# A change to a kernel

A Trainium2 kernel in raw Bass. Each change is traced through the code before it is run; then its result is given, and at the end why.

## The inputs

From the reference program:

~~~python
kernel_name = 'mk_decoder_preln_d1_seqx_r2_3ebc81'
~~~

The reference program's inputs, by name, type and shape:

~~~text
x: float32 [4, 2048, 512]
ctx_1024: float32 [4, 77, 512]
L0_attn_log_dt: float32 [64]
L0_attn_log_Lambda_real: float32 [64]
L0_attn_Lambda_imag: float32 [64]
L0_attn_V: complex64 [64, 64]
L0_attn_Vinv: complex64 [64, 64]
L0_xattn_Wq: float32 [512, 512]
L0_xattn_Wk: float32 [512, 512]
L0_xattn_Wv: float32 [512, 512]
L0_xattn_Wo: float32 [512, 512]
L0_ffn_W_exp: float32 [512, 2048]
L0_ffn_b_exp: float32 [2048]
L0_ffn_up_weights: float32 [11, 1024, 2, 2]
L0_ffn_up_bias: float32 [2048]
L0_ffn_down_weights: float32 [11, 1024, 2, 2]
L0_ffn_W_con: float32 [2048, 512]
L0_ffn_b_con: float32 [512]
L0_ffn_down_bias: float32 [512]
~~~

## The kernel

This version passes the check below. Parts that the changes do not touch are left out, as marked.

~~~python
import concourse.bass as bass
from concourse import mybir
from contextlib import ExitStack
import math
def decoder_layer(nc, x, ctxT, log_dt, log_re, lam_im, vt, vinv, wqT, wkT, wvT, woT, wexpT, bexp, upbias,
                  lo_up, lo_dn, hi_up, hi_dn, wcon, bcon, dbias, ident_in, out):
    F32, F32R, I32 = mybir.dt.float32, mybir.dt.float32r, mybir.dt.int32
    ALU = mybir.AluOpType
    ACT = mybir.ActivationFunctionType
    AX = mybir.AxisListType
    P = 128
    NB, S, D = x.shape
# ... lines 13 to 28 left out
    MC = HID // P
# ... lines 30 to 35 left out
    T = GT // P
    NG = NB * S // GT
# ... lines 38 to 60 left out
    PROD, HC, HW = 7, MC // 2, D // 2
    UNITS = HC * PROD
# ... lines 63 to 174 left out
    wc_s = prep.put("wc_s", [P, PROD, HW], F32)
    wc_h = prep.put("wc_h", [P, PROD, HW], F32R)
# ... lines 177 to 185 left out
    assert len(spots) >= 2 * PROD
# ... lines 187 to 192 left out
    before = spots[-1] + 8 * GT
# ... lines 194 to 206 left out
    for at in spots[2 * PROD:]:
# ... lines 208 to 214 left out
    with ExitStack() as ctx:
# ... lines 216 to 243 left out
        x1_loaded, x2_stored = sem("x1_loaded"), sem("x2_stored")
# ... lines 245 to 248 left out
        xn2_ready = sem("xn2_ready")
        pre_pe, pre_hi, pre_lo = sem("pre_pe"), sem("pre_hi"), sem("pre_lo")
        pe_slot, act_hi, dve_slot = sem("pe_slot"), sem("act_hi"), sem("dve_slot")
        s_done, top_ready, max_step, e_ready = sem("s_done"), sem("top_ready"), sem("max_step"), sem("e_ready")
        exp_ps, exp_done = sem("exp_ps"), sem("exp_done")
        sum_step, rinv_ready, p_ready = sem("sum_step"), sem("rinv_ready"), sem("p_ready")
        wc_loaded, wc_step, wc_ready = sem("wc_loaded"), sem("wc_step"), sem("wc_ready")
        wc_hi, wc_lo, wc_stored = sem("wc_hi"), sem("wc_lo"), sem("wc_stored")
# ... lines 257 to 259 left out
        xn3_ready, x3_pe, x3_raw, x3_mix = sem("xn3_ready"), sem("x3_pe"), sem("x3_raw"), sem("x3_mix")
# ... lines 261 to 275 left out
        A11, S2, A12, S3, S1, A22, S4 = range(PROD)
        B11, T2, B21, T3, T1, T4, B22 = range(PROD)
        Q11, Q12, Q21, Q22 = range(4)
        SPLIT_ORDER = (B11, T3, T2, B21, B22, T4, T1)
        MIX_BEFORE = {B11: 0, B21: 0, B22: 0, T3: 1, T2: 2, T4: 3, T1: 4}
        X_SOURCE = {B11: 0, T2: 0, T1: 0, T3: 1, T4: 1, B21: 2, B22: 3}
# ... lines 282 to 292 left out
        up_unit = lambda p, c, j: unit(p, PROD * c + j)
# ... lines 294 to 298 left out
        mixed = lambda p, c, o: 2 * HC * p + 2 * c + (1 if o == T3 else 2)
        split = lambda p, e: UNITS * p + e + 1
        x_split = lambda p, o: PROD * p + SPLIT_ORDER.index(o) + 1
# ... lines 302 to 366 left out
        def _(sp):
# ... lines 368 to 456 left out
            def store_x2(g):
                sp.wait_ge(dve_slot, SLOTS * g + O_SLOT[3] + 1)
                sp.dma_start(x2_g[g - 2], x1[:, (g + 2) % 4, :, :]).then_inc(x2_stored, 16)
                sp.wait_ge(x2_stored, (g - 1) * 16)
            def turn(g):
                sp.wait_ge(x1_loaded, g * 16 + 32)
                store_x2(g)
                sp.dma_start(x1[:, (g + 2) % 4, :, :], x1_ld[g + 2]).then_inc(x1_loaded, 16)
            def load_wc(n):
                for j in range(4):
                    sp.wait_ge(fold_stored[j], 16 * 2)
                after(sp, wc_stored, 32 * n)
                d, c = (wu_d, n) if n < HC else (wd_d, n - HC)
                first, second = (wc_s[:, 0:3:2], wc_s[:, 3:6:2]) if n < HC else (wc_s[:, 0:4:3], wc_s[:, 2:6:3])
                for to, m in ((first, c), (second, c + HC)):
                    sp.dma_start(to, d[m].rearrange("p (a n) -> p a n", a=2)).then_inc(wc_loaded, 16)
            def store_wc(n):
                sp.wait_ge(wc_lo, 2 * n + 2)
                if n < HC:
                    to = wup_d[:, PROD * n:PROD * (n + 1)]
                else:
                    to = wdn_d.rearrange("p (j k) h n -> p j k h n", k=HC)[:, :, n - HC]
                sp.dma_start(to[:, :, 0], raw(wc_h[:, :, :])).then_inc(wc_stored, 16)
                sp.dma_start(to[:, :, 1], wc_s[:, :, :]).then_inc(wc_stored, 16)
            load_wc(0)
            store_wc(0)
            load_wc(1)
            for g in range(2, NG - 2):
                b = g // GB
                turn(g)
                store_wc(g - 1)
                load_wc(g)
                if b and g % GB == 0:
                    if b < NB - 1:
                        sp.wait_ge(s_done, T * g)
                        load_k(b + 1)
                    sp.wait_ge(pe_slot, SLOTS * g + V_SLOT[-1] + 1)
                    load_v(b)
            def load_x2(g):
                sp.dma_start(X[:, g % 2 * T:(g % 2 + 1) * T, :], x2_g[g]).then_inc(x2_loaded[g % 2], 16)
            def load_ring(n):
                p, b = divmod(n, UNITS)
                d, b = (wup_d, b) if b < UNITS // 2 else (wdn_d, b - UNITS // 2)
                if n >= RING:
                    sp.wait_ge(unit_done, WB * (n - RING) + WB)
                sp.dma_start(raw(ring[:, n % RING]), d[:, WB * b:WB * (b + 1)]).then_inc(w_loaded[n % RING], 16)
            store_x2(NG - 2)
            sp.wait_ge(pe_slot, SLOTS * (NG - 1))
            load_x2(0)
            load_x2(1)
            store_wc(NG - 3)
            load_wc(NG - 2)
            store_x2(NG - 1)
# ... lines 510 to 520 stand in the diff
            def store_out(p):
                for i in range(2):
                    sp.wait_ge(dn_sum, dn_summed(p, DN_11))
                    sp.wait_ge(x_added, 2 * p + 2)
                    sp.wait_ge(xr_ready, 2 * p + i + 1)
                    if i:
                        sp.wait_ge(x_last, p + 1)
                    sp.dma_start(out_g[2 * p + i], X[:, i * T:(i + 1) * T, :]).then_inc(out_stored, 16)
            for p in range(NP):
                for b in range(UNITS):
                    if UNITS * p + b + RING < UNITS * NP:
                        load_ring(UNITS * p + b + RING)
                    if b == 6 and p:
                        store_out(p - 1)
                    if b == 10 and p < NP - 1:
                        sp.wait_ge(out_stored, 32 * p) if p else None
                        load_x2(2 * p + 2)
                        load_x2(2 * p + 3)
                    if b == UNITS // 2 + 11:
                        sp.wait_ge(x3_pe, 8 * min(p + 2, NP))
                        for i in range(2):
                            sp.dma_start(X[:, i * T:(i + 1) * T, :], x2_g[2 * p + i]).then_inc(xr_loaded, 16)
            store_out(NP - 1)
            sp.wait_ge(out_stored, 32 * NP)
        @block.gpsimd
        def _(pool):
            nc.gpsimd.memset(rh[:, :].bitcast(F32), 0.0)
            nc.gpsimd.memset(rl[:, :].bitcast(F32), 0.0).then_inc(r_zero, 1)
            link = Link(pool, lo_step)
            def paths(w, up, loaded, ready):
                pool.wait_ge(loaded, 16)
                for s in range(1, LOS):
                    n = 2 ** s
                    old, new = w[:, lo_at[s - 1]:lo_at[s]], w[:, lo_at[s]:lo_at[s + 1]]
                    if up:
                        new = new.rearrange("p (c o l) -> p c o l", o=2, l=n)
                        old = old.rearrange("p (c l) -> p c l", l=n).unsqueeze(2).broadcast_to([P, MC, 2, n])
                    else:
                        new = new.rearrange("p (h o) -> p h o", o=2)
                        old = old.unsqueeze(2).broadcast_to([P, MC * n, 2])
                    ins = nc.gpsimd.tensor_tensor(new, new, old, ALU.mult)
                    if s < LOS - 1:
                        link(ins)
                    else:
                        ins.then_inc(ready, 1)
            paths(wgu, True, lo_loaded[0], tup_ready)
            nc.gpsimd.memset(mhalf[:, :], -0.5).then_inc(half_ready, 1)
            def rsqrt(n, read, count):
                after(pool, read, count)
                pool.wait_ge(half_ready, 1)
                pool.wait_ge(ln_var, n + 1)
                nc.gpsimd.tensor_tensor(rstd[:, :], var_e[:, :], mhalf[:, :], ALU.pow).then_inc(ln_pow, 1)
                pool.wait_ge(ln_pow, n + 1)
                nc.gpsimd.tensor_tensor(nmr[:, :], nmean[:, :], rstd[:, :], ALU.mult).then_inc(ln_ready, 1)
            rsqrt(0, xn1_ready, 0)
            paths(wgd, False, lo_loaded[1], tdn_ready)
            rsqrt(1, xn1_ready, T)
            def body(g, m, i, more, ahead):
                md = HIS - 1 - m
                yd_parts(pool, g)
                after(pool, dn_b, 2 * g)
                after(pool, dn_a, 2 * g)
                pool.wait_ge(hiw_loaded, 32)
                ca, cb, q = pair(md, i, 1)
                nc.gpsimd.tensor_tensor(td[:, 1, 1, :], yd[:, cb, :],
                                        hiw[:, 1, md, q, 2:3].broadcast_to([P, D]), ALU.mult).then_inc(dn_p[1], 1)
                for p in dn_p:
                    pool.wait_ge(p, g + 1)
                pool.wait_ge(dn_q, 2 * g + 2)
                if ahead:
                    rsqrt(g + 2, xn1_ready, T * (g + 2))
                for d in range(2):
                    ca, cb, q = pair(md, i, d)
                    nc.gpsimd.tensor_tensor(yd[:, ca, :], td[:, d, 0, :], td[:, d, 1, :], ALU.add).then_inc(dn_a, 1)
                for d in range(2 if more else 1):
                    ca, cb, q = pair(m, i, d)
                    for o, c in ((0, ca), (1, cb)):
                        pool.wait_ge(up_mul, 8 * g + 4 * d + 4)
                        pool.wait_ge(bup_back, 1)
                        nc.gpsimd.tensor_tensor(xu[:, c, 0:XW], tu[:, d, 2 * o, 0:XW], tu[:, d, 2 * o + 1, 0:XW],
                                                ALU.add).then_inc(up_add, 1)
            s5_loop(pool, body)
            rsqrt(NG, xn1_ready, T * NG)
            pool.wait_ge(fold_pe, MC)
            nc.gpsimd.memset(vh[:, :, :].bitcast(F32), 0.0)
            nc.gpsimd.memset(vl[:, :, :].bitcast(F32), 0.0)
            for e in es:
                z = nc.gpsimd.memset(e[:, :, CK:CKP], 0.0)
            z.then_inc(v_zero, 1)
            pool.wait_ge(fold_pe, 2 * MC)
            pool.wait_ge(upb_ready, 1)
            for b in range(2):
                nc.gpsimd.memset(kh[:, b].bitcast(F32), 0.0)
                nc.gpsimd.memset(kl[:, b].bitcast(F32), 0.0).then_inc(k_zero, 1)
            pool.wait_ge(v_zero, 1)
            def norm(g, has):
                if not has(0):
                    return
                if has(1):
                    rsqrt(NG + 1 + g, xn2_ready, g + 1)
                if g == 0:
                    for j in (2, 3):
                        pool.wait_ge(fold_stored[j], 16 * 2)
                    nc.gpsimd.memset(pt2[:, :, :].bitcast(F32), 0.0).then_inc(p_zero, 1)
                for t in range(T):
                    pool.wait_ge(rinv_ready, T * g + t + 1)
                    e = es[t % 2][:, :, 0:CK].rearrange("p f (h k) -> p f h k", k=L)
                    r = rinv[:, t % 2, :].rearrange("p (f h) -> p f h", f=KC)
# ... lines 629 to 637 stand in the diff
            pool.wait_ge(ob_ready, 1)
            def bias(p, i):
                pool.wait_ge(xr_loaded, 32 * p + 32)
                for t in range(T):
                    x = tt(X[:, i * T + t, :], X[:, i * T + t, :], ob[:, :], ALU.add)
                x.then_inc(xr_ready, 1)
            def add_x(p, out, u, i, n):
                pool.wait_ge(dn_sum, dn_summed(p, n))
                pool.wait_ge(xr_loaded, 32 * p + 32)
                if p == NP - 1:
                    pool.wait_ge(xr_ready, 2 * p + i + 1)
                cols = slice(0, HW) if out == 0 else slice(HW, D)
                for t in range(T):
                    x = X[:, i * T + t, cols]
                    ins = tt(x, x, U[:, u + t // 2, t % 2 * HW:(t % 2 + 1) * HW], ALU.add)
                ins.then_inc(x_added, 1)
            for p in range(NP):
                if p < NP - 1:
                    for i in range(2):
                        rsqrt(2 * NG + 2 * p + 2 + i, xn3_ready, 2 * p + 2 + i)
                else:
                    bias(p, 0)
                    bias(p, 1)
                add_x(p, 1, 2, 1, DN_22)
                add_x(p, 1, 2, 0, DN_21)
                if p < NP - 1:
                    pool.wait_ge(x_added, 2 * p + 2)
                    bias(p, 0)
                    pool.wait_ge(x_last, p + 1)
                    bias(p, 1)
        @block.scalar
        def _(act):
            A = nc.scalar.activation
            col = lambda k: sm[:, k:k + 1]
            act.wait_ge(s5_dve, 1)
            A(col(13), col(12), ACT.Sin)
            A(col(14), col(12), ACT.Sin, scale=0.5).then_inc(s5_act, 1)
            def apply_tile(xs, xn, t):
                return A(xn[:, t, :], xs[:, t, :], ACT.Identity, bias=nmr[:, t:t + 1], scale=rstd[:, t:t + 1])
            def apply(xs, xn, ready):
                for t in range(T):
                    ins = apply_tile(xs, xn, t)
                ins.then_inc(ready, 1)
            def apply1(g):
                act.wait_ge(ln_ready, g + 1)
                after(act, t1_done, KC * g)
                for t in range(T):
                    pairs = xn1[:, t // 2 * 2 * D:(t // 2 + 1) * 2 * D].rearrange("p (b t n) -> p t b n", t=2, n=HS)
                    A(pairs[:, t % 2], xa[:, g % 4, t, :].rearrange("p (b n) -> p b n", n=HS), ACT.Identity,
                      bias=nmr[:, t:t + 1], scale=rstd[:, t:t + 1]).then_inc(xn1_ready, 1)
            def hi1_piece(g, c):
                act.wait_ge(t1_done, KC * g + c + 1)
                A(xt1h[:, g % 2, c, :], ps[:, c, :], ACT.Copy).then_inc(hi1_done, 1)
# ... lines 691 to 744 left out
            def apply2(g):
                act.wait_ge(ln_ready, NG + g + 1)
                apply(x1[:, g % 4], xn2, xn2_ready)
# ... lines 748 to 764 left out
                if c == 1:
                    apply2(1)
            def apply3(g):
                act.wait_ge(ln_ready, 2 * NG + g + 1)
                xs = X[:, g % 2 * T:(g % 2 + 1) * T]
                apply(xs, xs, xn3_ready)
            def raw_x(p, i, bank):
                act.wait_ge(x3_pe, 8 * p + i + 1)
                if p:
                    act.wait_ge(t1_mixed, HC * (p - 1) + i + 1)
                A(rawx[:, i // 2, i % 2, :], ps[:, bank, :], ACT.Copy).then_inc(x3_raw, 1)
            def hi_x3(p, o):
                act.wait_ge(x3_raw, 8 * p + 8)
                after(act, x3_mix, 4 * p + MIX_BEFORE[o])
                A(xth[o][:, :, :], rawx[:, X_SOURCE[o]], ACT.Copy).then_inc(x3_hi, 1)
            def high_weights(n):
                act.wait_ge(wc_ready, n + 1)
                A(wc_h[:, :, :], wc_s[:, :, :], ACT.Copy).then_inc(wc_hi, 1)
            def load_table(func):
                act.wait_ge(half_ready, 1)
                A(unused[:, :], mhalf[:, 0:1], func)
            load_table(ACT.Exp)
            his = Slots(act_hi, HI_SLOTS)
            def attn_act(g, has):
                his.start()
                def hi(out, n):
                    act.wait_ge(pe_slot, SLOTS * g + n + 1)
                    bank = ps[:, 4 + n % 4, :]
                    if len(out.shape) == 3:
                        bank = bank[0:out.shape[0]].rearrange("p (j n) -> p j n", j=4)
                    his.done(A(out, bank, ACT.Copy), hi_slot(n))
                def hi_p(t, d):
                    if has(d):
                        for q, part in ((0, pth[:, 0:KC]), (1, pth[:, KC:2 * KC]), (2, pt2[0:KT])):
                            hi(part[:, :, t * P:(t + 1) * P], P_SLOT[t] + q)
                def hi_x(c):
                    if has(1):
                        hi(xt2h[:, c, :], X_SLOT[c])
                def hi_v(f):
                    if has(-1):
                        hi(aoh[:, f, :], V_SLOT[f])
                def hi_q(o):
                    if has(1):
                        hi(qh[:, o, :], Q_SLOT + o)
                def exp(t):
                    if has(0):
                        act.wait_ge(top_ready, T * g + t + 1)
                        for h in range(HB, HPC):
                            for f in range(KC):
                                at, j = h * KC + f, f * HPC + h
                                e = A(es[t % 2][:, f, h * L:(h + 1) * L], ps[:, h, f * LP:f * LP + L], ACT.Exp,
                                      bias=rmax[:, t % 2, at:at + 1], accum_out=rsum[:, t % 2, j:j + 1])
                        e.then_inc(exp_ps, 1)
# ... lines 818 to 848 stand in the diff
                        act.wait_ge(fold_stored[j], 16 * 2)
                    act.wait_ge(p_zero, 1)
                hi_p(0, 0)
                hi_x(2)
                exp(2)
                hi_x(3)
                hi_p(1, 0)
                exp(3)
                for o in range(KC):
                    hi_q(o)
                if isinstance(g, int) and g == 0:
                    act.wait_ge(wo_loaded, 16)
                    A(woh[:, :, :], wo_raw[:, :, :], ACT.Copy).then_inc(wo_hi, 1)
            attn_loop(act, attn_act)
            def gelu(p, c, q, i, chunk, src=None):
                if p == 0 and c == HC - 2 and i == 0:
                    act.wait_ge(x2_stored, 16 * NG)
                dst = G[q][c][:, :]
                A(dst, dst if src is None else src, ACT.Gelu, bias=up_b[:, chunk:chunk + 1]).then_inc(gelu_done, 1)
            def hi_g(p, e):
                o, c = divmod(e, HC)
                if o in (B11, B21, B22):
                    act.wait_ge(gelu_done, gelued(p, c, {B11: GELU_11, B21: GELU_21, B22: GELU_22}[o]))
                    src = G[{B11: Q11, B21: Q21, B22: Q22}[o]][c][:, :]
                elif o in (T2, T3):
                    act.wait_ge(mix_done, mixed(p, c, o))
                    src = G[Q12][c][:, :] if o == T3 else rawx[:, c // 2, c % 2, :]
                else:
                    act.wait_ge(t1_mixed if o == T1 else t4_mixed, HC * p + c + 1)
                    src = G[Q11 if o == T1 else Q21][c][:, :]
                if e >= GR:
                    act.wait_ge(unit_done, dn_unit(p, e - GR))
                elif p:
                    act.wait_ge(unit_done, unit(p, -1))
                A(gh[e % GR][:, :], src, ACT.Copy).then_inc(g_hi, 1)
            for p in range(NP):
                more = p < NP - 1
                for c in range(HC):
                    act.wait_ge(unit_done, up_unit(p, c, A11))
                    if c >= 2:
                        act.wait_ge(up_sum, summed(p, c - 2, SUM_12))
                    elif c:
                        after(act, x_last, p)
                    else:
                        after(act, x_added, 2 * p)
                    A(U[:, 2 - 2 * (c % 2)], ps[:, 4 * (c % 2) + UP_BANK[A11], :], ACT.Copy).then_inc(first_copied, 1)
                    act.wait_ge(unit_done, up_unit(p, c, A12))
                    gelu(p, c, Q11, GELU_11, c, ps[:, 4 * (c % 2) + UP_BANK[A12], :])
                    if c == HC - 1:
                        for e in range(GR):
                            hi_g(p, e)
                    if more and c == 6:
                        apply3(2 * p + 2)
# ... lines 902 to 907 left out
                for e in range(GR, UNITS):
                    hi_g(p, e)
                    if more and e == GR:
                        apply3(2 * p + 3)
# ... lines 912 to 916 left out
                    if more and 0 <= i < 8:
                        raw_x(p + 1, i, 6 + i % 2)
                    if more and e in X_HI_AT:
                        hi_x3(p + 1, SPLIT_ORDER[X_HI_AT.index(e)])
        @block.vector
        def _(dve):
# ... lines 923 to 1100 left out
            def stats3(g):
                dve.wait_ge(x2_loaded[g % 2], 16 * (g // 2) + 16)
                stats(2 * NG + g, X[:, g % 2 * T:(g % 2 + 1) * T])
# ... lines 1104 to 1112 left out
            def low_weights(n, part):
                dve.wait_ge(wc_hi, n + 1)
                ops = slice(0, 4) if part == 0 else slice(4, PROD)
                sub(wc_s[:, ops], wc_s[:, ops], wc_h[:, ops]).then_inc(wc_lo, 1)
            def mix_x(p, i):
                rx = lambda o, a, b, op: V.tensor_tensor(rawx[:, o], rawx[:, a], rawx[:, b], op).then_inc(x3_mix, 1)
                dve.wait_ge(x3_raw, 8 * p + 8)
                if i == 0:
                    rx(1, 3, 1, ALU.subtract)
                    return
                dve.wait_ge(x3_mix, 4 * p + i)
                dve.wait_ge(x3_lo, x_split(p, (B11, T3, T2)[i - 1]))
                if i == 1:
                    rx(0, 1, 0, ALU.add)
                elif i == 2:
                    rx(1, 0, 2, ALU.subtract)
                else:
                    rx(0, 3, 0, ALU.subtract)
            def split_first(a, b):
                for o in SPLIT_ORDER[a:b]:
                    if MIX_BEFORE[o]:
                        mix_x(0, MIX_BEFORE[o] - 1)
                    lo_x3(0, o)
            def lo_x3(p, o):
                dve.wait_ge(x3_hi, x_split(p, o))
                sub(xtl[o][:, :, :], rawx[:, X_SOURCE[o]], xth[o][:, :, :]).then_inc(x3_lo, 1)
            los = Slots(dve_slot, SLOTS)
            def attn_dve(g, has):
                los.start()
                def lo(out, hi, n):
                    dve.wait_ge(act_hi, HI_SLOTS * g + hi_slot(n) + 1)
                    bank = ps[:, 4 + n % 4, :]
                    if len(out.shape) == 3:
                        bank = bank[0:out.shape[0]].rearrange("p (j n) -> p j n", j=4)
                    los.done(sub(out, bank, hi), n)
                def lo_p(t, d):
                    if has(d):
                        for q, part, high in ((0, ptl[:, 0:KC], pth[:, 0:KC]), (1, ptl[:, KC:2 * KC], pth[:, KC:2 * KC]),
                                              (2, pt2[KB:KB + KT], pt2[0:KT])):
                            tok = slice(t * P, (t + 1) * P)
                            lo(part[:, :, tok], high[:, :, tok], P_SLOT[t] + q)
                def lo_x(c):
                    if has(1):
                        lo(xt2l[:, c, :], xt2h[:, c, :], X_SLOT[c])
                def lo_v(f):
                    if has(-1):
                        lo(aol[:, f, :], aoh[:, f, :], V_SLOT[f])
                def lo_q(o):
                    if has(1):
                        lo(ql[:, o, :], qh[:, o, :], Q_SLOT + o)
                def residual(t, d):
                    if has(d):
                        dve.wait_ge(pe_slot, SLOTS * g + O_SLOT[t] + 1)
                        xs = x1[:, (g + d + 4) % 4, t, :]
                        los.done(V.tensor_tensor(xs, xs, ps[:, 4 + O_SLOT[t] % 4, :], ALU.add), O_SLOT[t])
                def shift(t):
                    if not has(0):
                        return
                    n = T * g + t
                    sc = ps[:, 0:HPC, 0:KC * LP].rearrange("p h (f k) -> p h f k", k=LP)[:, :, :, 0:L]
                    mx = rmax[:, t % 2, :].rearrange("p (h f) -> p h f", f=KC)
                    dve.wait_ge(s_done, n + 1)
                    V.tensor_reduce(mx[:, HB:], sc[:, HB:], AX.X, ALU.max, negate=True).then_inc(top_ready, 1)
                    V.tensor_reduce(mx[:, 0:HB], sc[:, 0:HB], AX.X, ALU.max).then_inc(max_step, 1)
                    dve.wait_ge(max_step, n + 1)
                    V.tensor_tensor(es[t % 2][:, :, 0:HB * L].rearrange("p f (h k) -> p h f k", k=L), sc[:, 0:HB],
                                    mx[:, 0:HB].unsqueeze(3).broadcast_to([P, HB, KC, L]), ALU.subtract).then_inc(e_ready, 1)
                def sums(t):
                    if not has(0):
                        return
                    n = T * g + t
                    dve.wait_ge(exp_done, n + 1)
                    V.tensor_reduce(rsum[:, t % 2, :].rearrange("p (f h) -> p f h", f=KC)[:, :, 0:HB],
                                    es[t % 2][:, :, 0:HB * L].rearrange("p f (h k) -> p f h k", k=L), AX.X, ALU.add).then_inc(sum_step, 1)
                    dve.wait_ge(sum_step, n + 1)
                    dve.wait_ge(exp_ps, n + 1)
                    V.reciprocal(rinv[:, t % 2, :], rsum[:, t % 2, :]).then_inc(rinv_ready, 1)
                lo_p(2, -1)
# ... lines 1191 to 1212 stand in the diff
                lo_v(3)
# ... lines 1214 to 1219 stand in the diff
                    dve.wait_ge(p_zero, 1)
                lo_p(0, 0)
                shift(2)
                lo_x(2)
                residual(0, -1)
# ... lines 1225 to 1234 stand in the diff
                if 1 <= g < NG:
                    low_weights(g - 1, 0)
                sums(3)
                if 1 <= g < NG:
                    low_weights(g - 1, 1)
                if has(2):
                    spread2(g + 2, range(0, 2))
                lo_q(1)
                if has(2):
                    spread2(g + 2, range(2, T))
                lo_q(2)
                lo_q(3)
                if isinstance(g, int) and g == 0:
                    dve.wait_ge(wo_hi, 1)
                    sub(wol[:, :, :], wo_raw[:, :, :], woh[:, :, :]).then_inc(wo_lo, 1)
            attn_loop(dve, attn_dve)
            add = lambda o, a, b: V.tensor_tensor(o, a, b, ALU.add)
            def lo_g(p, e):
                o, c = divmod(e, HC)
                src = {B11: G[Q11], B21: G[Q21], B22: G[Q22], T3: G[Q12], T1: G[Q11], T4: G[Q21]}
                src = rawx[:, c // 2, c % 2, :] if o == T2 else src[o][c][:, :]
                dve.wait_ge(g_hi, split(p, e))
                sub(gl[e % GR][:, :], src, gh[e % GR][:, :]).then_inc(g_lo, 1)
            def dn_add(p, i):
                two = lambda b: ps[:, b:b + 2, :]
                dve.wait_ge(unit_done, dn_unit(p, HC * {DN_U2: S2, DN_U3: S3, DN_22: S1, DN_11: A12, DN_21: A22, DN_12: S4}[i] + HC - 1))
                u2, u3 = U[:, 0:2], U[:, 2:4]
                if i == DN_U2:
                    dve.wait_ge(first_copied, copied(p, HC))
                    ins = add(u2, two(DN_BANK[S2]), u2)
                elif i == DN_U3:
                    dve.wait_ge(dn_sum, dn_summed(p, DN_U2))
                    ins = add(u3, two(DN_BANK[S3]), u2)
                elif i == DN_22:
                    dve.wait_ge(dn_sum, dn_summed(p, DN_U3))
                    ins = add(u3, two(DN_BANK[S1]), u3)
                elif i == DN_11:
                    dve.wait_ge(xr_loaded, 32 * p + 32)
                    if p == NP - 1:
                        dve.wait_ge(xr_ready, 2 * p + 1)
                    xs = X[:, 0:T, 0:HW]
                    ins = add(xs, xs, two(DN_BANK[A12]).rearrange("p a (t n) -> p (a t) n", n=HW))
                elif i == DN_21:
                    dve.wait_ge(x_added, 2 * p + 1)
                    ins = add(u3, two(DN_BANK[A22]), u2)
                else:
                    dve.wait_ge(dn_sum, dn_summed(p, DN_21))
                    add(u2, two(DN_BANK[S4]), u2).then_inc(dn_sum, 1)
                    dve.wait_ge(dn_sum, dn_summed(p, DN_12))
                    if p == NP - 1:
                        dve.wait_ge(xr_ready, 2 * p + 2)
                    xs = X[:, T:2 * T, 0:HW]
                    add(xs, xs, u2.rearrange("p a (t n) -> p (a t) n", n=HW)).then_inc(x_last, 1)
                    return
                ins.then_inc(dn_sum, 1)
            def mix_g(p, c):
                dve.wait_ge(gelu_done, gelued(p, c, GELU_12))
                V.tensor_tensor(G[Q12][c][:, :], G[Q22][c][:, :], G[Q12][c][:, :], ALU.subtract).then_inc(mix_done, 1)
                dve.wait_ge(mix_done, mixed(p, c, T3))
                add(rawx[:, c // 2, c % 2, :], G[Q12][c][:, :], G[Q11][c][:, :]).then_inc(mix_done, 1)
            def mix_t1(p, c):
                dve.wait_ge(mix_done, mixed(p, c, T2))
                dve.wait_ge(g_lo, split(p, c))
                V.tensor_tensor(G[Q11][c][:, :], G[Q22][c][:, :], rawx[:, c // 2, c % 2, :], ALU.subtract).then_inc(t1_mixed, 1)
            def mix_t4(p, c, i):
                if i == 0:
                    dve.wait_ge(g_lo, split(p, HC * B21 + c))
# ... lines 1302 to 1306 left out
            for p in range(NP):
                more = p < NP - 1
                for c in range(HC):
                    b = lambda j: ps[:, 4 * (c % 2) + UP_BANK[j], :]
                    u2, u3 = U[:, 2 - 2 * (c % 2)], U[:, 3 - 2 * (c % 2)]
                    if p == 0 and c == HC - 2:
                        dve.wait_ge(x2_stored, 16 * NG)
                        dve.wait_ge(ob_ready, 1)
                    if c == 0:
                        dve.wait_ge(x2_stored, 16 * (NG - 2))
# ... lines 1317 to 1348 left out
                for e in range(1, UNITS):
# ... lines 1350 to 1354 left out
                    if HC * B21 + 1 <= e < HC * B21 + 1 + HC:
                        mix_t4(p, e - HC * B21 - 1, 0)
                    if HC * B21 + 3 <= e < HC * B21 + 3 + HC:
                        mix_t4(p, e - HC * B21 - 3, 1)
                    if more and e in X_MIX_AT:
                        mix_x(p + 1, X_MIX_AT.index(e))
                    if more and e in X_LO_AT:
                        lo_x3(p + 1, SPLIT_ORDER[X_LO_AT.index(e)])
# ... lines 1363 to 1365 left out
        def _(pe):
# ... lines 1367 to 1468 left out
            pe.wait_ge(xn2_ready, 1)
# ... lines 1470 to 1485 left out
            def turn3(p, i, bank):
                pe.wait_ge(xn3_ready, 2 * p + 2)
                grp, f = i // 2 % 2, i // 4 * 2 + i % 2
                for t in range(T):
                    mm = pe.transpose(ps[:, bank, t * P:(t + 1) * P], X[:, grp * T + t, f * P:(f + 1) * P], ident[:, :])
                mm.then_inc(x3_pe, 1)
            slots = Slots(pe_slot, SLOTS)
            def attn_pe(g, has):
# ... lines 1494 to 1502 left out
                def scores(t):
                    if not has(0):
                        return
                    if t == 0:
                        if isinstance(g, int) and g == 0:
                            pe.wait_ge(pre_lo, 2 * KC)
                        else:
                            pe.wait_ge(dve_slot, SLOTS * g)
                        pe.wait_ge(k_loaded, (g // GB + 1) * 32)
                    after(pe, e_ready, T * g + t)
                    after(pe, exp_ps, T * g + t)
                    tok = slice(t * P, (t + 1) * P)
                    b = (g // GB) % 2
                    for f in range(KC):
                        cols = slice(f * LP, (f + 1) * LP)
                        for i, (q, k) in enumerate(((qh, kh), (qh, kl), (ql, kh))):
                            for h in range(HPC):
                                at = slice(h * HD, (h + 1) * HD)
                                mm = pe.matmul(ps[:, h, cols], q[at, f, tok], k[at, b, f, :], start=(i == 0), stop=(i == 2))
                    mm.then_inc(s_done, 1)
                def turn_p(t, d):
                    if not has(d):
                        return
                    pe.wait_ge(p_ready, T * g + T * d + t + 1)
                    for q in range(3):
                        b = bank(P_SLOT[t] + q)
                        for j in range(4):
                            keys = es[t % 2][:, j, q * P:min(q * P + P, CKP)]
                            mm = pe.transpose(b[0:keys.shape[1], j * P:(j + 1) * P], keys, ident[:, :])
                        slots.done(mm, P_SLOT[t] + q)
                def turn_x(c):
                    if not has(1):
                        return
                    if c == 0:
                        pe.wait_ge(xn2_ready, g + 2)
                    slots.done(turn2(bank(X_SLOT[c]), c), X_SLOT[c])
                def values(f):
                    if not has(-1):
                        return
                    if f == 0:
                        pe.wait_ge(dve_slot, SLOTS * g + P_SLOT[3] + 3)
                        pe.wait_ge(v_loaded, (g + GB - 1) // GB * 16 * 2 * len(pieces))
                    b = bank(V_SLOT[f])
                    passes = [(c, v, pt[:, KC * c + f, :]) for c in (1, 0) for v, pt in ((vh, pth), (vh, ptl), (vl, pth))]
                    passes[3:3] = [(2, v, pt2[:, f, :]) for v in (vh, vl)]
                    passes.append(passes.pop(1))
                    for i, (c, v, pt) in enumerate(passes):
                        mm = pe.matmul(b[0:VW[c]], v[:, f, V_AT[c]:V_AT[c + 1]], pt,
                                       start=(i == 0), stop=(i == len(passes) - 1))
                    slots.done(mm, V_SLOT[f])
                def project(t, d):
                    if not has(d):
                        return
                    if t == 0:
                        pe.wait_ge(dve_slot, SLOTS * g + V_SLOT[-1] + 1)
                        pe.wait_ge(wo_lo, 1)
# ... lines 1559 to 1567 stand in the diff
                if not start:
                    scores(1)
                values(0)
                turn_x(0)
                values(1)
                turn_x(1)
                if start:
# ... lines 1575 to 1594 stand in the diff
                if has(1):
                    pe.wait_ge(dve_slot, SLOTS * g + X_SLOT[3] + 1)
                    for o in range(KC):
                        slots.done(query(bank(Q_SLOT + o), o), Q_SLOT + o)
            attn_loop(pe, attn_pe)
            def weights(p, n):
                b = n // WB
                if n % WB == 0:
                    pe.wait_ge(w_loaded[b % RING], 16 * ((UNITS * p + b) // RING + 1))
                w = ring[:, b % RING, n % WB]
                return w[:, 0], w[:, 1]
            def up(p, c, j):
                wh, wl = weights(p, PROD * c + j)
                if c == 0:
                    pe.wait_ge(x3_lo, x_split(p, j))
                if j == A12:
                    pe.wait_ge(first_copied, copied(p, c))
                elif j == A22:
                    pe.wait_ge(up_sum, summed(p, c, SUM_U3))
                elif j == S4:
                    pe.wait_ge(up_sum, summed(p, c, SUM_22))
                elif c >= 2:
                    if j == A11:
                        pe.wait_ge(gelu_done, gelued(p, c - 2, GELU_11))
                    else:
                        pe.wait_ge(up_sum, summed(p, c - 2, {S2: SUM_U2, S3: SUM_21, S1: SUM_12}[j]))
                elif p == 0:
                    if c == 0:
                        pe.wait_ge(x3_raw, 8)
                    else:
                        pe.wait_ge(dve_slot, SLOTS * (NG + 1) + O_SLOT[3] + 1)
                elif c == 0:
                    pe.wait_ge(dn_sum, dn_summed(p - 1, DN_11 if j in (A11, S2) else DN_12))
                elif j in (A11, S2):
                    pe.wait_ge(dn_sum, dn_summed(p - 1, DN_21))
                else:
                    pe.wait_ge(x3_raw, 8 * p + 8)
                bank = ps[:, 4 * (c % 2) + UP_BANK[j], :]
                split3(pe, bank, [(wh[:, k * P:(k + 1) * P], wl[:, k * P:(k + 1) * P], xth[j][:, k, :], xtl[j][:, k, :]) for k in range(2)],
                       first=j in (A11, S2, S3, S1), go_on=True).then_inc(unit_done, 1)
            def down(p, e):
                j, c = divmod(e, HC)
                wh, wl = weights(p, UNITS + e)
                if c == 0:
                    if j == A11:
                        pe.wait_ge(gelu_done, gelued(p, HC - 2, GELU_11))
                        pe.wait_ge(up_sum, summed(p, HC - 2, SUM_U2))
                    elif j == S2:
                        pe.wait_ge(up_sum, summed(p, HC - 2, SUM_12))
                    elif j == S3:
                        pe.wait_ge(gelu_done, gelued(p, HC - 1, GELU_11))
                    elif j == A12:
                        pe.wait_ge(first_copied, copied(p, HC))
# ... lines 1648 to 1660 left out
            for p in range(NP):
                for c in range(HC):
                    for j in range(PROD):
                        up(p, c, j)
                for e in range(UNITS):
                    down(p, e)
                    i = e - TURN_AT
                    if p < NP - 1 and 0 <= i < 8:
                        if i < 2:
                            pe.wait_ge(up_sum, summed(p, HC - 1, SUM_12))
                        else:
                            pe.wait_ge(x3_raw, 8 * (p + 1) + i - 1)
                        turn3(p + 1, i, 6 + i % 2)
# ... lines 1674 to 1735 left out
~~~

## The check

Each version is built for the chip and then run in the instruction-level simulator with its race detector on. The run must end, and the outputs must be finite and agree with the reference within bounds. A version can fail by a data race, a semaphore race, a deadlock, NaN or inf, wrong values, a read of memory that it has not written, or a refusal by the build. The simulator fills memory that was never written with NaN and refuses most reads of bytes that still belong to an earlier tile.

## Change 1, to the kernel above

~~~diff
--- before.py
+++ after.py
@@ -510,11 +510,11 @@
             store_wc(NG - 2)
             load_wc(NG - 1)
             store_x2(NG)
-            store_wc(NG - 1)
-            sp.wait_ge(wc_stored, 32 * NG)
             sp.wait_ge(pe_slot, SLOTS * NG + V_SLOT[-1] + 1)
             for n in range(RING):
                 load_ring(n)
+            store_wc(NG - 1)
+            sp.wait_ge(wc_stored, 32 * NG)
             store_x2(NG + 1)
             sp.dma_start(ob[:, :], bcon).then_inc(ob_loaded, 16)
             sp.dma_start(ob2[:, :], dbias).then_inc(ob_loaded, 16)
@@ -629,9 +629,11 @@
                     for f in range(KC):
                         mul = nc.gpsimd.tensor_tensor(e[:, f], e[:, f], r[:, f].unsqueeze(2).broadcast_to([P, HPC, L]), ALU.mult)
                     mul.then_inc(p_ready, 1)
+                    if g == NG - 1 and t == 0:
+                        rsqrt(2 * NG, xn2_ready, NG)
+                    if g == NG - 1 and t == 1:
+                        rsqrt(2 * NG + 1, xn3_ready, 1)
             attn_loop(pool, norm)
-            rsqrt(2 * NG, xn2_ready, NG)
-            rsqrt(2 * NG + 1, xn3_ready, 1)
             tt = nc.gpsimd.tensor_tensor
             pool.wait_ge(ob_loaded, 32)
             tt(ob[:, :], ob[:, :], ob2[:, :], ALU.add).then_inc(ob_ready, 1)
@@ -818,31 +820,41 @@
                         act.wait_ge(e_ready, T * g + t + 1)
                         e = es[t % 2][:, :, 0:HB * L]
                         A(e, e, ACT.Exp).then_inc(exp_done, 1)
+                if g == NG:
+                    for i in range(4):
+                        raw_x(0, i, i)
                 hi_p(2, -1)
+                if g == NG:
+                    for i in range(4, 8):
+                        raw_x(0, i, i - 4)
                 hi_p(3, -1)
                 exp(0)
                 if has(1) and not (isinstance(g, int) and g == 0):
                     apply2(g + 1)
                 if g == NG:
                     load_table(ACT.Gelu)
-                    apply3(0)
+                    act.wait_ge(x2_stored, 16 * (NG - 2))
+                    hi_x3(0, B11)
+                    hi_x3(0, T3)
                 hi_v(0)
                 hi_x(0)
                 if g == NG:
-                    apply3(1)
+                    hi_x3(0, T2)
                 exp(1)
                 hi_v(1)
+                if g == NG - 1:
+                    apply3(0)
                 hi_x(1)
                 hi_v(2)
                 hi_v(3)
                 if 1 <= g <= NG:
                     high_weights(g - 1)
+                if g == NG - 1:
+                    apply3(1)
                 if g == NG:
-                    for i in range(8):
-                        raw_x(0, i, i % 4)
-                    act.wait_ge(x2_stored, 16 * (NG - 2))
+                    hi_x3(0, B21)
                     act.wait_ge(wc_stored, 32 * NG)
-                    for o in SPLIT_ORDER:
+                    for o in SPLIT_ORDER[4:]:
                         hi_x3(0, o)
                 if isinstance(g, int) and g == 0:
                     for j in range(4):
@@ -1191,22 +1203,22 @@
                 if has(1) and not (isinstance(g, int) and g == 0):
                     moments2(g + 1)
                 residual(2, -2)
-                if g == NG:
-                    stats3(0)
                 shift(0)
                 lo_p(3, -1)
                 sums(0)
                 residual(3, -2)
+                if g == NG - 1:
+                    stats3(0)
                 if g == NG:
-                    stats3(1)
-                if g == NG + 1:
-                    split_first(5, PROD)
+                    split_first(0, 2)
                 shift(1)
                 lo_v(0)
                 lo_x(0)
                 if 1 <= g <= NG:
                     mix_weights(g - 1)
                 sums(1)
+                if g == NG - 1:
+                    stats3(1)
                 lo_v(1)
                 lo_x(1)
                 lo_v(2)
@@ -1214,6 +1226,7 @@
                 if g == NG:
                     low_weights(g - 1, 0)
                     low_weights(g - 1, 1)
+                    split_first(2, 3)
                 if isinstance(g, int) and g == 0:
                     for j in range(4):
                         dve.wait_ge(fold_stored[j], 16 * 2)
@@ -1225,10 +1238,12 @@
                 sums(2)
                 lo_x(3)
                 if g == NG:
-                    split_first(0, 3)
+                    split_first(3, 4)
                 residual(1, -1)
                 if g == NG:
-                    split_first(3, 5)
+                    split_first(4, 5)
+                if g == NG + 1:
+                    split_first(5, PROD)
                 lo_p(1, 0)
                 shift(3)
                 lo_q(0)
@@ -1559,9 +1574,18 @@
                     tok = slice(t * P, (t + 1) * P)
                     slots.done(split3(pe, bank(O_SLOT[t]), [(aoh[:, f, tok], aol[:, f, tok], woh[:, f, :], wol[:, f, :])
                                                             for f in range(KC)]), O_SLOT[t])
+                if g == NG:
+                    pe.wait_ge(e_ready, T * NG)
+                    pe.wait_ge(exp_ps, T * NG)
+                    for i in range(4):
+                        turn3(0, i, i)
                 turn_p(2, -1)
                 project(2, -2)
                 scores(0)
+                if g == NG:
+                    for i in range(4):
+                        pe.wait_ge(x3_raw, i + 1)
+                        turn3(0, 4 + i, i)
                 turn_p(3, -1)
                 project(3, -2)
                 start = isinstance(g, int) and g == 0
@@ -1575,20 +1599,11 @@
                     scores(1)
                 values(2)
                 values(3)
-                if g == NG:
-                    pe.wait_ge(e_ready, T * NG)
-                    pe.wait_ge(exp_ps, T * NG)
-                    for i in range(4):
-                        turn3(0, i, i)
                 turn_p(0, 0)
                 scores(2)
                 turn_x(2)
                 project(0, -1)
                 turn_x(3)
-                if g == NG:
-                    for i in range(4):
-                        pe.wait_ge(x3_raw, i + 1)
-                        turn3(0, 4 + i, i)
                 project(1, -1)
                 turn_p(1, 0)
                 scores(3)
~~~

### Trace

1. The hunks, in diff order.
 - SP: `load_ring(n)` for the first RING blocks moves ahead of `store_wc(NG - 1)` and `sp.wait_ge(wc_stored, 32 * NG)`. Touches `ring`, `wup_d`, `w_loaded`, `wc_stored`.
 - Pool: `rsqrt(2 * NG, ...)` and `rsqrt(2 * NG + 1, ...)` move from after `attn_loop` into `norm` at `g == NG - 1`, after t = 0 and t = 1. Touches `rstd`, `nmr`, `ln_pow`, `ln_ready`.
 - ACT: at NG, `raw_x` 0..3 goes before `hi_p(2, -1)` and 4..7 after it. `apply3(0)`/`apply3(1)` move to NG-1. `hi_x3` for B11, T3, T2 and B21 spreads through NG, with the last three after `wc_stored`.
 - DVE: `stats3(0)`/`stats3(1)` move to NG-1. `split_first` is cut into (0,2), (2,3), (3,4), (4,5) at NG, and (5,PROD) goes later in NG+1.
 - PE: `turn3(0, ...)` on banks 0..3 moves to the start of NG, in two groups of four.

2. SP: does a ring load read `wup_d` before it is stored? The first RING blocks take the `wup_d` branch, written by `store_wc(n)` for n < HC. `load_wc(NG - 1)` precedes them and holds `after(sp, wc_stored, 32 * n)`, so 32*(NG-1) has been requested, which covers stores 0..NG-2. The DMA ordering is therefore by completion counts. Whether `ring` shares bytes with `wc_s` or `wc_h` depends on placement lines left out, so that point stays open.

3. Pool, LayerNorm counters. `norm(g)` with `has(1)` runs up to g = NG-2, giving indices NG+1..2NG-1, so `ln_ready` stands at 2NG. The new calls bring it to 2NG+1 and 2NG+2, matching `apply3(0)` and `apply3(1)`. The first call needs `xn2_ready` = NG, reached by `apply2(NG-1)` in iteration NG-2, and `ln_var` from `stats3(0)`. The DVE places `stats3(0)` after `sums(0)`, and Pool reaches it after the t = 0 multiply that needs `sums(0)`. No cycle there.

4. Second call: `rsqrt(2 * NG + 1, xn3_ready, 1)` needs `apply3(0)`, which ACT runs after `hi_v(1)` in NG-1. PE's `values(1)` needs only earlier work of that iteration. `p_ready` for t = 1 is raised before the rsqrt, so `turn_p(1, 0)` is not held. `rstd` and `nmr` are not overwritten before `apply3(0)` has read them, by that same wait.

5. X arrives in time for NG-1? SP issues `load_x2(0)` and `load_x2(1)` after `sp.wait_ge(pe_slot, SLOTS * (NG - 1))`, which needs only iterations 0..NG-2. `stats3(0)` waits `x2_loaded[0]` at 16. This closes without waiting on later work of NG-1. `x2_g[0]` and `x2_g[1]` were stored by `store_x2(2)` and `store_x2(3)`, each waited for.

6. PE at the start of NG: banks 0..3 last held scores of group NG-1. The waits `e_ready` = T*NG and `exp_ps` = T*NG cover the DVE and ACT readers; the `top_ready` reduce is covered because `exp_ps` follows it. The Trainium skill's PSUM page makes concurrent access to one bank and quadrant an error, and these waits prevent that. `xn3_ready` = 2 comes from `apply3(1)` in ACT's NG-1, before `hi_p(0, 0)`, so no iteration-NG work is needed. The second four transposes wait `x3_raw` i+1, which ACT raises before `hi_p(2, -1)`. That handoff closes.

7. ACT against DVE at NG, walked with `x3_mix` values. `SPLIT_ORDER` is (B11, T3, T2, B21, B22, T4, T1), and `MIX_BEFORE` is T3: 1, T2: 2, T4: 3, T1: 4.
 - ACT: after `raw_x` 4..7, `x3_raw` = 8. `x2_stored` at 16*(NG-2) comes from `store_x2(NG - 1)`, whose residual is in NG-1. `hi_x3(0, B11)` passes and `x3_hi` = 1.
 - DVE: `split_first(0, 2)` visits B11 and T3. B11 gives `lo_x3`, needing `x3_hi` = 1. T3 calls `mix_x(0, 0)`, so `x3_mix` = 1.
 - ACT: `hi_x3(0, T3)` waits for 1 and passes, so `x3_hi` = 2. DVE's `lo_x3(0, T3)` passes.
 - ACT then runs `hi_v(0)` and meets `hi_x3(0, T2)`, whose line `after(act, x3_mix, 4 * p + MIX_BEFORE[o])` asks for 2.

8. Who raises `x3_mix` to 2? Only `mix_x` increments it. `mix_x(0, 1)` is called when `split_first` reaches T2, index 2, hence in `split_first(2, 3)`. `split_first(0, 2)` stops short of it. In the DVE stream that call sits after `lo_v(0)`, `mix_weights(g - 1)`, `lo_v(1)`, `lo_v(2)`, `lo_v(3)` and both `low_weights` calls.

9. Can DVE get there while ACT is held? `lo_v(1)` has `dve.wait_ge(act_hi, HI_SLOTS * g + hi_slot(n) + 1)` for V_SLOT[1]. That increment comes from ACT's `hi_v(1)`, placed after `hi_x3(0, T2)`. At g = NG, `has(-1)` refers to group NG-1, which is live: PE's `values` and SP's wait on `SLOTS * NG + V_SLOT[-1] + 1` show it. So the V copies really are issued and waited for. ACT queues in strict FIFO, so `hi_v(1)` cannot overtake. The `low_weights(NG - 1, 0)` wait on `wc_hi` = NG would also block, since `high_weights(NG - 1)` comes after `hi_v(3)`.

10. Could an earlier surplus of `x3_mix` release ACT? The other printed `mix_x` calls are `mix_x(p + 1, ...)` in the feed-forward loop, which follows `attn_loop` on the DVE. `split_first` with later ranges also follows `split_first(2, 3)`. Nothing raises it to 2. The body of `after` is left out, but its uses with counts such as `32 * n` are waits that vanish at zero; here the count is 2.

11. The rest of the split, briefly. `hi_x3(0, B21)` and `SPLIT_ORDER[4:]` keep the order that `x_split` counts. T4 and T1 wait for mixes 3 and 4 from `split_first(5, PROD)` in NG+1. ACT would meet T4 at the end of its NG block, before `hi_p(0, 0)`, where `has(0)` is false; the DVE needs no further hi copy from ACT there. That part closes apart from the earlier stop.

12. Weighing: the ring placement and the early `rawx` write depend on allocation lines not printed and show no fault. The T2 wait is a cycle on every schedule: ACT holds at `x3_mix` = 2, DVE holds at `act_hi` for V_SLOT[1], and each one's release lies behind the other's wait. The run is expected to stop in iteration NG with ACT and DVE waiting on each other.

Verdict before the run: it deadlocks (chance of passing: 3 in 100).

### Result

The version deadlocked.

~~~text
DeadlockException: Deadlock detected!
simulate(): machine quiescent with 7 timeline(s) still parked — deadlock:
  Core 0: DVE waits for ACT, ACT waits for DVE.
  The program has branches, so an instruction said to be still to come may never run.
  Core 0: DVE is stuck at I-11519 (EventSemaphore, just before kernel.py:1002): act_hi (Sem181) is 391 and must be >= 393. ACT I-5619 (Activation, kernel.py:797) would add 2, but comes 2 instructions after I-5617, where ACT is stuck; 2 more instructions would add to it.
  Core 0: ACT is stuck at I-5617 (Activation, kernel.py:781): x3_mix (Sem213) is 1 and must be >= 2. DVE I-11532 (TensorTensor, kernel.py:1130) would add 1, but comes 8 instructions after I-11519, where DVE is stuck; 30 more instructions would add to it.
  Core 0: PE is stuck at I-22301 (EventSemaphore, just before kernel.py:340): dve_slot (Sem182) is 457 and must be >= 462. DVE I-11520 (TensorTensor, kernel.py:1002) would add 2, but comes 1 instruction after I-11519, where DVE is stuck; 6 more instructions would add to it.
  Core 0: PL is stuck at I-2676 (TensorTensor, kernel.py:639): ob_loaded (Sem198) is 0 and must be >= 32. SP I-633 (DMACopy, kernel.py:519) would add 16, but comes 4 instructions after I-627, where SP is stuck; 1 more instruction would add to it.
  Core 0: SP is stuck at I-627 (DMACopy, kernel.py:479): wc_lo (Sem196) is 30 and must be >= 32. DVE I-11526 (TensorTensor, kernel.py:1002) would add 1, but comes 5 instructions after I-11519, where DVE is stuck; 1 more instruction would add to it.
~~~

## Trying a fix

Steps 7 to 9 found it: ACT's I-5617 is `hi_x3(0, T2)`, with `x3_mix` 1 of 2; DVE's I-11519 is `lo_v(1)`, with `act_hi` 391 of 393. The T2 copy must follow `hi_v(3)` and `high_weights`, which `split_first(2, 3)` waits behind.

~~~diff
--- before.py
+++ after.py
@@ -839,6 +839,4 @@
                 hi_v(0)
                 hi_x(0)
-                if g == NG:
-                    hi_x3(0, T2)
                 exp(1)
                 hi_v(1)
@@ -853,4 +851,5 @@
                     apply3(1)
                 if g == NG:
+                    hi_x3(0, T2)
                     hi_x3(0, B21)
                     act.wait_ge(wc_stored, 32 * NG)
~~~

ACT now issues every V copy and `high_weights` before T2, so DVE reaches `mix_x(0, 1)` and raises `x3_mix` to 2. The `x3_hi` order stays T2, then B21. T4 and T1 still close through NG+1, and no count changes. The deadlock may have hidden a race: the early ring loads and the four high copies ahead of `wc_stored` rest on placement lines left out. That is the main doubt. Chance of passing: 66 in 100.

The patched version passed the check.

The run confirms that the cycle is gone and that no race the check can see lay behind it; a chip was not tried. The patch cures the fault. It gives up only T2's high copy between the V copies; B11 and T3 stay early, and T2 stays ahead of the `wc_stored` wait. Another place, untested, is DVE: `split_first(2, 3)` directly after `split_first(0, 2)`. The forecast's doubt about placement rested on left-out lines.

## Why change 1 failed

Where two engines hand work to each other in both directions, each in queue order, an increment must not stand behind a wait whose release needs that increment. Before the change every `hi_x3` came after `hi_v(3)` and `high_weights`, so no V copy stood behind a mix. The rule comes from the code's waits and the message. With the strict FIFO that the Trainium skill's TensorE page gives ACT and DVE, a chip would hang too (not run).

The trace in hindsight. Steps 7 to 9 decided it, and they hold. Step 9's second block, "`low_weights(NG - 1, 0)` wait on `wc_hi` = NG", would close a second cycle through the same ACT wait: DVE would meet it after `lo_v(3)`. Moving T2 below `hi_v(3)` alone would leave it; the patched version puts T2 below `high_weights` as well. Step 2 left the ring's placement open. The patched version keeps that SP order and passed, so the check found no fault in it, which settles nothing for a chip. Step 10's reading of `after` rested on a left-out body, and the message bears it out with "must be >= 2".

To carry over. When pieces of a two-engine split are interleaved into copies that the same engines already hand over, walk both queues together: each wait's increment must come ahead of any wait that depends on the waiting engine's later instructions.
